# A change to a kernel

A Trainium2 kernel in raw Bass. Each change is traced through the code before it is run; then its result is given, and at the end why.

## The inputs

From the reference program:

~~~python
kernel_name = 'mk_seq_postln_d2_jaxref_r8_52eb91'
~~~

The reference program's inputs, by name, type and shape:

~~~text
L0_attn_x: float32 [2, 2048, 256]
L0_attn_w_qkv: float32 [768, 256]
L0_attn_w_swiglu: float32 [2048, 256]
L0_attn_w_out: float32 [256, 1024]
L0_ffn_W_base: float32 [256, 256]
L0_ffn_b_base: float32 [256]
L0_ffn_A_s: float32 [256, 16]
L0_ffn_B_s: float32 [16, 256]
L0_ffn_A_r: float32 [6, 256, 16]
L0_ffn_B_r: float32 [6, 16, 256]
L0_ffn_W_router: float32 [256, 6]
L0_ffn_b_router: float32 [6]
L1_attn_in_proj_w: float32 [512, 256]
L1_attn_gate_proj_w: float32 [512, 256]
L1_attn_out_proj_w: float32 [256, 512]
L1_attn_conv_w: float32 [512, 4]
L1_attn_conv_b: float32 [512]
L1_attn_dt_w: float32 [8, 64]
L1_attn_dt_b: float32 [8]
L1_attn_A_log: float32 [8, 64]
L1_attn_Bp: float32 [8, 64]
L1_attn_Cp: float32 [8, 64]
L1_attn_Dp: float32 [8, 64]
L1_ffn_gate_weight: float32 [8, 256]
L1_ffn_w_gate: float32 [8, 176, 256]
L1_ffn_w_up: float32 [8, 176, 256]
L1_ffn_w_down: float32 [8, 256, 176]
L1_ffn_sw_gate: float32 [352, 256]
L1_ffn_sw_up: float32 [352, 256]
L1_ffn_sw_down: float32 [256, 352]
~~~

## The kernel

This version passes the check below. Parts that the changes do not touch are left out, as marked.

~~~python
from contextlib import ExitStack
import numpy as np
import concourse.bass as bass
from concourse import mybir
ALU = mybir.AluOpType
ACT = mybir.ActivationFunctionType
F32 = mybir.dt.float32
F16 = mybir.dt.float16
BF16 = mybir.dt.bfloat16
U32 = mybir.dt.uint32
AX_X = mybir.AxisListType.X
P = 128
B, S, D = 2, 2048, 256
N = 512
CH = S // N
TT = N // P
KD = D // P
DFF = 1024
E0, R0 = 6, 16
ER = E0 * R0
HL = ER + E0 + R0
INNER, NH, DCONV = 512, 8, 4
CT = INNER // P
E1, F1, FS = 8, 176, 352
HID = E1 * F1 + FS
M0 = FS % P
SH = -(-FS // P)
RT = E1 * F1 // P
EPS_RMS, EPS_LN = 1.1920929e-07, 1e-05
WS = 256.0
IWS = 1.0 / WS
G = 8
NEG = -3.0e38
HT0 = DFF // P
HT1 = SH + RT
NB, NBL = 4, 2
HR = 4
W_PARTS = [("qkv", KD * 3 * D), ("swi", KD * 2 * DFF), ("wo", HT0 * D), ("lora_a", KD * HL),
           ("base", KD * D), ("lora_b", D), ("inp", KD * INNER), ("gatep", KD * INNER), ("outp", CT * D),
           ("eg", KD * (HID + E1)), ("eu", KD * HID), ("ed", HT1 * D)]
W_AT = {}
W_COLS = 0
# ... lines 43 to 45 left out
PIECES = 11
PC = -(-W_COLS // PIECES)
S_PARTS = [("conv_w", CT * DCONV), ("conv_b", CT), ("A_log", CT), ("Bp", CT), ("Cp", CT), ("Dp", CT), ("dt_b", CT),
           ("dt_w", CT * P), ("b_router", E0)]
S_AT = {}
S_COLS = 0
# ... lines 52 to 54 left out
C_PARTS = [("ident", P), ("iota", G), ("sel_q", 2 * P), ("sel_g", HL), ("sel_cw", RT * P)]
C_AT = {}
C_COLS = 0
# ... lines 58 to 64 left out
    def put(name, k, width, column_of):
        for m in range(width):
            for part in range(3):
                c[part * G + column_of(m), C_AT[name][0] + k * width + m] = 1.0
# ... lines 69 to 74 left out
def light1(s):
    return ([("rms", s, 0), ("xn", s, 0), ("double", s, 0), ("T", s, 0)] + [("qkv", s, j) for j in range(6)]
            + [("sumsq", s, 0), ("rqk", s, 0), ("spread", s, 0), ("qkn", s, 0), ("qkn", s, 1),
               ("cum", s, 0), ("inv", s, 0), ("inv", s, 1), ("cum", s, 1), ("y", s, 0), ("inv", s, 2), ("inv", s, 3), ("y", s, 1)])
def light2(s, more):
    return ([("ln", s, 0), ("norm", s, 0), ("T", s, 1), ("h112", s, 0), ("route", s, 0), ("soft", s, 0),
             ("spread", s, 1), ("hw", s, 0), ("out", s, 1), ("ln", s, 1), ("norm", s, 1), ("T", s, 2)]
            + [("pj", s, 0)] + [x for j in range(1, CT) for x in (("pj", s, j), ("silu", s, j - 1))]
            + [("silu", s, CT - 1)] + [("dt", s, j) for j in range(CT)] + [("softplus", s, j) for j in range(CT)]
            + [("ct", s, 0)]
            + [x for j in range(1, CT) for x in (("ct", s, j), ("comb", s, j - 1))] + [("comb", s, CT - 1)] + [("load", s, 0)] * more
            + [("out", s, 2), ("ln", s, 2), ("norm", s, 2), ("T", s, 3)])
def ffn0(s):
    return [("f0", s, i) for i in range(HT0 + 2)]
def ffn1(s):
    f = [("f1", s, i) for i in range(HT1 + 2)]
    return f[:1] + [("route", s, 1)] + f[1:2] + [("soft", s, 1)] + f[2:3] + [("spread", s, 2)] + f[3:]
def end(s):
    return [("ln", s, 3), ("norm", s, 3), ("store", s, 0)]
def merge(runs, *chains):
    out, done = [], [0, 0]
    for k, n in enumerate(runs):
        out += chains[k % 2][done[k % 2]:done[k % 2] + n]
        done[k % 2] += n
    assert done == [len(c) for c in chains], (done, [len(c) for c in chains])
    return out
def round_of(runs, more):
    return merge(runs, ffn0(0) + light2(0, more) + ffn1(0) + end(0) + (light1(0) if more else []),
                 light1(1) + ffn0(1) + light2(1, more) + ffn1(1) + end(1))
def with_pieces(order, after):
    out = []
    for k, step in enumerate(order):
        out.append(step)
        out += [("piece", 0, j) for j in after if after[j] == k + 1]
    return out
RUNS = {"body": [0, 1, 3, 2, 2, 1, 4, 1, 2, 2, 1, 5, 2, 1, 1, 1, 1, 2, 1, 2, 1, 5, 3, 1, 1, 2, 4, 1, 3, 1, 2, 1, 3,
# ... lines 111 to 116 left out
PRO = ([("load", 0, 0), ("consts", 0, 0), ("fetch", 0, 0), ("load", 1, 0), ("fetch", 0, 1)] + light1(0)[:2] + [("prep", 0, 0)]
       + light1(0)[2:])
SCHEDULE = {"pro": with_pieces(PRO, {0: 10, 1: 11, 2: 18}),
            "first": with_pieces(round_of(RUNS["body"], True), {3: 1, 4: 2, 5: 6, 6: 7, 7: 10, 8: 16, 9: 44, 10: 46}),
            "body": round_of(RUNS["body"], True), "epi": round_of(RUNS["epi"], False)}
REGIONS = ("pro", "first", "body", "epi")
def tiles_of(name, i):
    if name == "T":
        return [(k, "light") for k in range(KD)]
    if name in ("qkv", "sumsq", "spread", "qkn", "route", "h112", "hw", "pj", "dt"):
        return [(0, "light")]
    if name == "ct":
        return [("gate", "light")]
    if name == "out":
# ... lines 131 to 140 left out
class Banks:
    def __init__(self):
        self.place, self.totals, self.base, self.last = {}, {}, {}, {}
        before = {b: 0 for b in range(8)}
        for region in REGIONS:
# ... lines 146 to 148 left out
            for name, s, i in SCHEDULE[region]:
                for tile, where in tiles_of(name, i):
# ... lines 151 to 160 left out
                    used[b] += 1
            self.totals[region], self.base[region], self.last[region] = used, dict(before), last
            times = CH - 2 if region == "body" else 1
            before = {b: before[b] + times * used[b] for b in range(8)}
def hidden_index():
    first, n = {}, {}
    for region in SCHEDULE:
        n[region] = 0
        for name, s, i in SCHEDULE[region]:
            if name in ("f0", "f1") and i == 0:
                first[region, name, s] = n[region]
                n[region] += HT0 if name == "f0" else HT1
    return first, n["body"]
class Signal:
    def __init__(self, sem, name, per):
        self.name, self.per = name, per
        self.sems = [sem(f"{name}{s}") for s in range(B)]
        self.n = [0] * B
    def __getitem__(self, s):
        return self.sems[s]
    def at(self, c, j):
        it, ahead = c
        return it * self.per + (ahead * self.per + j)
    def start(self, s):
        assert self.n[s] in (0, self.per), (self.name, self.n)
        self.n[s] = 0
    def one(self, s):
        self.n[s] += 1
        return 1
    def last(self, s, c):
        return self.at(c, self.n[s])
def bass_two_postnorm_layers(nc, x, wpack, small, const, out):
# ... lines 193 to 195 left out
    with ExitStack() as ctx:
        def sb(name, shape, dt=F32):
            return ctx.enter_context(nc.sbuf_tensor(name, shape, dt))
        def sem(name):
            return ctx.enter_context(nc.semaphore(name))
        def sems(name):
            return [sem(f"{name}{s}") for s in range(B)]
        bank = [ctx.enter_context(nc.psum_tensor(f"bank{b}", [P, N], F32)) for b in range(8)]
# ... lines 204 to 214 left out
        BC = sb("BC", [P, CT])
        Dh = sb("Dh", [P, CT])
        negA = sb("negA", [P, CT])
        tok = [sb(f"tok{s}", [P, TT, D]) for s in range(B)]
        xTh = [sb(f"xTh{s}", [P, KD, N], F16) for s in range(B)]
        xTl = [sb(f"xTl{s}", [P, KD, N], F16) for s in range(B)]
        slot = [sb(f"slot{s}", [P, 10, N]) for s in range(B)]
        xin = [slot[s][:, 8:10, :].rearrange("p a (t d) -> p (a t) d", d=D) for s in range(B)]
        cTh = [sb(f"cTh{s}", [P, CT, N], F16) for s in range(B)]
        cTl = [sb(f"cTl{s}", [P, CT, N], F16) for s in range(B)]
        hwh, hwl = sb("hwh", [P, N], F16), sb("hwl", [P, N], F16)
        HIST = DCONV - 1
        pj = [sb(f"pj{s}", [P, CT, HIST + N]) for s in range(B)]
        partsT = [sb(f"partsT{s}", [3 * G, N], BF16) for s in range(B)]
        small8 = [sb(f"small8{s}", [P, TT, G]) for s in range(B)]
# ... lines 230 to 238 left out
        mv = [sb(f"mv{s}", [P, TT, 2]) for s in range(B)]
        carry0 = [sb(f"carry0{s}", [P, 2 * KD]) for s in range(B)]
        carry1 = [sb(f"carry1{s}", [P, CT]) for s in range(B)]
        sg = sb("sg", [P, 2, N])
        h32 = sb("h32", [P, 2, N])
        hTh = sb("hTh", [P, HR, N], F16)
        hTl = sb("hTl", [P, HR, N], F16)
        sm_stat = [sb(f"sm_stat{s}", [P, 3, TT]) for s in range(B)]
        full = [sem(f"bank_full{b}") for b in range(8)]
        piece_in = [sem(f"piece_in{j}") for j in range(2)]
        consts_in, ident_ok, consts_ok = sem("consts_in"), sem("ident_ok"), sem("consts_ok")
        filled_ok = sem("filled_ok")
        piece_hi, piece_lo = sem("piece_hi"), sem("piece_lo")
        prep_a, prep_p, prep_v = sem("prep_a"), sem("prep_p"), sem("prep_v")
        silu_ok, h_ok = sem("silu_ok"), sem("h_ok")
        h_hi, h_lo, down_ok = sem("h_hi"), sem("h_lo"), sem("down_ok")
        x_in, stored = Signal(sem, "x_in", 16), Signal(sem, "stored", 16)
        squares = Signal(sem, "squares", 1)
        rstd = Signal(sem, "rstd", 5)
        var = Signal(sem, "var", 4)
        normed = Signal(sem, "normed", 5)
        x2 = Signal(sem, "x2", 1)
        xT_hi, xT_lo = Signal(sem, "xT_hi", 8), Signal(sem, "xT_lo", 8)
        qkv_in = Signal(sem, "qkv_in", 6)
        sq_in = Signal(sem, "sq_in", 4)
        sumsq_in = Signal(sem, "sumsq_in", 2)
        ms_qk, rqk_ok = Signal(sem, "ms_qk", 1), Signal(sem, "rqk_ok", 1)
        parts_ok = Signal(sem, "parts_ok", 3)
        partsT_ok = Signal(sem, "partsT_ok", 3)
        qk_normed = Signal(sem, "qk_normed", 4)
        qk_exp = Signal(sem, "qk_exp", 4)
        den_ok, y_ok = Signal(sem, "den_ok", 4), Signal(sem, "y_ok", 2)
        c_hi, c_lo = Signal(sem, "c_hi", 6), Signal(sem, "c_lo", 6)
        logits = Signal(sem, "logits", 2)
        soft_in, soft_exp = Signal(sem, "soft_in", 2), Signal(sem, "soft_exp", 2)
        g_in = Signal(sem, "g_in", 1)
        h_in, hw_ok = Signal(sem, "h_in", 1), Signal(sem, "hw_ok", 1)
        hw_hi, hw_lo = Signal(sem, "hw_hi", 1), Signal(sem, "hw_lo", 1)
        pj_in, tap0 = Signal(sem, "pj_in", 4), Signal(sem, "tap0", 4)
        conv_ok, X_ok = Signal(sem, "conv_ok", 4), Signal(sem, "X_ok", 4)
        dt_abs, dt_exp, dt_ln = Signal(sem, "dt_abs", 4), Signal(sem, "dt_exp", 4), Signal(sem, "dt_ln", 4)
        dt_pos, dt_ok = Signal(sem, "dt_pos", 4), Signal(sem, "dt_ok", 4)
        decay_ok, drive_ok = Signal(sem, "decay_ok", 4), Signal(sem, "drive_ok", 4)
        tanh_ok, comb_ok = Signal(sem, "tanh_ok", 4), Signal(sem, "comb_ok", 4)
        own_v = Signal(sem, "own_v", 81)
        own_p = Signal(sem, "own_p", 5)
        hist_ok = [sem(f"hist_ok{s}") for s in range(B)]
        def wcols(part, k, width, a=0, n=None):
            at = W_AT[part][0] + k * width + a
            n = width if n is None else n
            return Wh[:, at:at + n], Wl[:, at:at + n]
        def expert_cols(part, k, i):
            extra = E1 if part == "eg" else 0
            if i == 0:
                return wcols(part, k, HID + extra, 0, M0 + extra)
            return wcols(part, k, HID + extra, M0 + extra + (i - 1) * P, P)
        def rows_of(name, i):
            return M0 if name == "f1" and i == 0 else P
        def pieces_to(part):
            at, n = W_AT[part]
            return -(-(at + n) // PC)
        def selcols(part, k, width):
            at = C_AT[part][0] - P - G + k * width
            return sel[0:3 * G, at:at + width]
        def smc(part, a=0, n=None):
            at, w = S_AT[part]
            return sm[:, at + a:at + a + (w - a if n is None else n)]
        LIGHT1 = {"rms", "xn", "double", "qkv", "sumsq", "rqk", "qkn", "cum", "inv", "y"}
        def chunk(region, it, name, s, i):
            ahead = name == "load" or (s == 0 and (name in LIGHT1 or (name in ("T", "spread") and i == 0)))
            return (0, 0) if region == "pro" else (it, int(ahead))
        class Place:
            def __init__(self, region, it, name, s, i):
                self.region, self.it, self.name, self.s, self.i = region, it, name, s, i
                self.c = chunk(region, it, name, s, i)
            def bank(self, tile=0):
                return banks.place[self.region, self.name, self.s, self.i, tile][0]
            def filled(self, tile=0):
                b, n, _ = banks.place[self.region, self.name, self.s, self.i, tile]
                n += banks.base[self.region][b] + 1
                if self.region == "body":
                    per = banks.totals["body"][b]
                    return self.it * per + (n - per)
                return n
            def number(self, i, name=None):
                return hidden_first[self.region, name or self.name, self.s] + i
            def tile(self, i, back=0, name=None):
                n = self.number(i, name) - back + 1
                return self.it * HB + (max(n, 0) if self.region == "first" else n) + 1
            def used(self, tile=0):
                b, _, last = banks.place[self.region, self.name, self.s, self.i, tile]
                if last is not None:
                    return readers(self.region, self.it, last)
                before = {"pro": None, "first": "pro", "body": "body", "epi": "body"}[self.region]
                if before is None or b not in banks.last[before]:
                    return []
                return readers(before, self.it, banks.last[before][b], 1)
        def readers(region, it, tile, back=0):
# ... lines 337 to 342 left out
            if name == "T":
                found = [(xT_hi, 2 * i + which + 1), (xT_lo, 2 * i + which + 1)]
            elif name == "ct":
                found = [(tanh_ok, i + 1)]
            elif name in ("f0", "f1"):
                found = [(var, 1 if name == "f0" else 4)]
            else:
                found = [{"qkv": (qkv_in, i + 1), "sumsq": (ms_qk, 1), "spread": (partsT_ok, i + 1),
                          "qkn": (qk_normed, 2 * i + 2), "route": (logits, i + 1), "h112": (h_in, 1),
                          "hw": (hw_ok, 1), "out": (var, i + 1), "pj": (pj_in, i + 1), "dt": (dt_pos, i + 1)}[name]]
            return [(signal[s], signal.at(c, j)) for signal, j in found]
        def walk(engine, steps):
            for region in REGIONS:
                if region == "body":
                    with engine.Fori(1, CH - 1) as it:
                        for name, s, i in SCHEDULE[region]:
                            if name in steps:
                                steps[name](Place(region, it, name, s, i), s, i)
                else:
                    for name, s, i in SCHEDULE[region]:
                        if name in steps:
                            steps[name](Place(region, CH - 1 if region == "epi" else 0, name, s, i), s, i)
        block = ctx.enter_context(nc.Block())
        @block.sync
        def _(sp):
            def load(at, s, i):
                if at.region != "pro":
                    sp.wait_ge(comb_ok[s], comb_ok.at((at.it, 0), CT))
                src = x[s][bass.ds((at.c[0] + at.c[1]) * N, N), :].rearrange("(t p) d -> p t d", p=P)
                sp.dma_start(xin[s], src).then_inc(x_in[s], 16)
            def store(at, s, i):
                sp.wait_ge(normed[s], normed.at(at.c, 5))
                dst = out[s][bass.ds((at.c[0] + at.c[1]) * N, N), :].rearrange("(t p) d -> p t d", p=P)
                sp.dma_start(dst, tok[s][:]).then_inc(stored[s], 16)
            def fetch(at, s, j):
                a, n = j * PC, min(PC, W_COLS - j * PC)
                stage = pj[j % 2][:].rearrange("p a n -> p (a n)")
                sp.dma_start(stage[:, 0:n], wpack[:, a:a + n]).then_inc(piece_in[j % 2], 16)
            def piece(at, s, j):
                if j + 2 < PIECES:
                    sp.wait_ge(piece_hi, j + 1)
                    sp.wait_ge(piece_lo, j + 1)
                    fetch(at, s, j + 2)
            def consts(at, s, i):
                stage = slot[1][:, 0:5, :].rearrange("p a n -> p (a n)")
                sp.dma_start(stage[:, 0:C_COLS], const).then_inc(consts_in, 16)
                sp.dma_start(sm[:], small).then_inc(consts_in, 16)
            walk(sp, {"consts": consts, "load": load, "store": store, "fetch": fetch, "piece": piece})
            for s in range(B):
                sp.wait_ge(stored[s], stored.at((CH, 0), 0))
        @block.tensor
        def _(pe):
            def mm3(dst, lhs, rhs, first, last):
                pe.matmul(dst, lhs[0], rhs[0], start=first, stop=False, skip_group_check=True)
                pe.matmul(dst, lhs[0], rhs[1], start=False, stop=False, skip_group_check=True)
                return pe.matmul(dst, lhs[1], rhs[0], start=False, stop=last, skip_group_check=True)
            def weights(at, part):
                if at.region in ("pro", "first"):
                    pe.wait_ge(piece_hi, pieces_to(part))
                    pe.wait_ge(piece_lo, pieces_to(part))
            def xT(s, k, t=None):
                c = slice(0, N) if t is None else slice(t * P, (t + 1) * P)
                return xTh[s][:, k, c], xTl[s][:, k, c]
            def T(at, s, t):
                pe.wait_ge(normed[s], normed.at(at.c, t + 1))
                if at.region == "pro":
                    pe.wait_ge(ident_ok, 1)
                src = slot[s][:, 0:2, :].rearrange("p a (t d) -> p (a t) d", d=D) if t == 0 else tok[s]
                for k in range(KD):
                    for reader, n in at.used(k):
                        pe.wait_ge(reader, n)
                    b = at.bank(k)
                    for tt in range(TT):
                        mm = pe.transpose(bank[b][:, tt * P:(tt + 1) * P], src[:, tt, k * P:(k + 1) * P], ident[:])
                    mm.then_inc(full[b], 1)
            def project(at, tile, part, width, a, m, s, turned=None):
                for reader, n in at.used(tile):
                    pe.wait_ge(reader, n)
                b = at.bank(tile)
                for k in range(KD):
                    if turned is not None:
                        pe.wait_ge(xT_hi[s], xT_hi.at(at.c, 2 * turned + k + 1))
                        pe.wait_ge(xT_lo[s], xT_lo.at(at.c, 2 * turned + k + 1))
                    mm = mm3(bank[b][0:m, :], wcols(part, k, width, a, m), xT(s, k), k == 0, k == KD - 1)
                mm.then_inc(full[b], 1)
            def qkv(at, s, j):
                if j == 0:
                    weights(at, "qkv")
                project(at, 0, "qkv", 3 * D, j * P, P, s, 0 if j == 0 else None)
            def sumsq(at, s, i):
                for reader, n in at.used():
                    pe.wait_ge(reader, n)
                b = at.bank()
                for j in range(2):
                    pe.wait_ge(sumsq_in[s], sumsq_in.at(at.c, j + 1))
                    for t in range(TT):
                        mm = pe.matmul(bank[b][:, t * G + j:t * G + j + 1], slot[s][:, 6 + 2 * j, t * P:(t + 1) * P],
                                       ones[:], start=True, stop=True)
                mm.then_inc(full[b], 1)
            def spread(at, s, e):
                for reader, n in at.used():
                    pe.wait_ge(reader, n)
                b = at.bank()
                pe.wait_ge(parts_ok[s], parts_ok.at(at.c, e + 1))
                dst = bank[b][:].bitcast(BF16)
                for t in range(TT):
                    src = parts[s][:, t, :, :].rearrange("p a g -> p (a g)")
                    mm = pe.transpose(dst[0:3 * G, t * P:(t + 1) * P], src, identb[:])
                mm.then_inc(full[b], 1)
            def select(at, tile, part, k, width, s, e):
                for reader, n in at.used(tile):
                    pe.wait_ge(reader, n)
                b = at.bank(tile)
                pe.wait_ge(partsT_ok[s], partsT_ok.at(at.c, e + 1))
                pe.matmul(bank[b][0:width, :], selcols(part, k, width), partsT[s][:], start=True,
                          stop=True).then_inc(full[b], 1)
            def qkn(at, s, j):
                select(at, 0, "sel_q", j, P, s, 0)
            def swiglu(at, s, i):
# ... lines 462 to 498 left out
                pe.wait_ge(h_hi, at.tile(j))
                pe.wait_ge(h_lo, at.tile(j))
# ... lines 501 to 520 left out
            def h112(at, s, i):
                weights(at, "lora_a")
                project(at, 0, "lora_a", HL, 0, HL, s, 1)
            def hw(at, s, i):
                select(at, 0, "sel_g", 0, HL, s, 1)
            def outp(at, s, m):
                weights(at, "lora_b" if m == 1 else "outp")
                for h in range(2):
                    for reader, n in at.used(h):
                        pe.wait_ge(reader, n)
                for k in range(KD + 1 if m == 1 else CT):
                    if m == 1 and k == KD:
                        pe.wait_ge(hw_hi[s], hw_hi.at(at.c, 1))
                        pe.wait_ge(hw_lo[s], hw_lo.at(at.c, 1))
                    if m == 2:
                        pe.wait_ge(c_hi[s], c_hi.at(at.c, 3 + k))
                        pe.wait_ge(c_lo[s], c_lo.at(at.c, 3 + k))
                    last = k == (KD if m == 1 else CT - 1)
                    for t in range(TT):
                        b = at.bank(t // 2)
# ... lines 541 to 551 left out
            def pjs(at, s, j):
                if j == 0:
                    weights(at, "inp")
                project(at, 0, "inp", INNER, j * P, P, s, 2 if j == 0 else None)
            def dts(at, s, j):
                for reader, n in at.used():
                    pe.wait_ge(reader, n)
                b = at.bank()
                pe.wait_ge(X_ok[s], X_ok.at(at.c, j + 1))
                pe.matmul(bank[b][:], smc("dt_w", j * P, P), slot[s][:, j, :], start=True, stop=True).then_inc(full[b], 1)
            def ct(at, s, j):
                weights(at, "gatep")
                project(at, "gate", "gatep", INNER, j * P, P, s)
            pe.sem_inc(down_ok, 1)
            walk(pe, {"T": T, "qkv": qkv, "sumsq": sumsq, "spread": spread, "qkn": qkn, "f0": swiglu, "f1": swiglu,
                      "route": route, "h112": h112, "hw": hw, "out": outp, "pj": pjs, "dt": dts, "ct": ct})
        @block.scalar
        def _(act):
            def piece(at, s, j):
                a, n = j * PC, min(PC, W_COLS - j * PC)
                act.wait_ge(piece_in[j % 2], 16 * (j // 2 + 1))
                stage = pj[j % 2][:].rearrange("p a n -> p (a n)")
                act.activation(Wh[:, a:a + n], stage[:, 0:n], ACT.Copy, scale=WS).then_inc(piece_hi, 1)
            def rms(at, s, i):
                act.wait_ge(x_in[s], x_in.at(at.c, 16))
                for t in range(TT):
                    ins = act.activation(slot[s][:, 2 + t, 0:D], xin[s][:, t, :], ACT.Square, scale=D ** -0.5,
                                         accum_out=stat[s][:, 0, t:t + 1])
                ins.then_inc(squares[s], 1)
            def T(at, s, t):
                for k in range(KD):
                    act.wait_ge(full[at.bank(k)], at.filled(k))
                    act.activation(xTh[s][:, k, :], bank[at.bank(k)][:], ACT.Copy).then_inc(xT_hi[s], 1)
            def qkv(at, s, j):
                act.wait_ge(full[at.bank()], at.filled())
                act.activation(slot[s][:, j, :], bank[at.bank()][:], ACT.Copy, scale=IWS).then_inc(qkv_in[s], 1)
                if j < 2 * KD:
                    if j == KD:
                        act.wait_ge(x2[s], x2.at(at.c, 1))
                    act.wait_ge(qkv_in[s], qkv_in.at(at.c, j + 1))
                    act.activation(slot[s][:, 6 + j, :], slot[s][:, j, :], ACT.Square).then_inc(sq_in[s], 1)
            def spread(at, s, e):
                act.wait_ge(full[at.bank()], at.filled())
                src = bank[at.bank()][:].bitcast(BF16)[0:3 * G, 0:N]
                act.activation(partsT[s][:], src, ACT.Copy).then_inc(partsT_ok[s], 1)
            def qkn(at, s, j):
                for a in range(2 * j, 2 * j + 2):
                    act.wait_ge(qk_normed[s], qk_normed.at(at.c, a + 1))
                    v = slot[s][:, a, :]
                    act.activation(v, v, ACT.Exp, scale=1.0 if j == 0 else -1.0).then_inc(qk_exp[s], 1)
            def y(at, s, j):
                act.wait_ge(y_ok[s], y_ok.at(at.c, j + 1))
                act.activation(cTh[s][:, j, :], slot[s][:, 2 + j, :], ACT.Copy).then_inc(c_hi[s], 1)
            def swiglu(at, s, i):
                tiles = HT1 if at.name == "f1" else HT0
                if i < tiles:
# ... lines 608 to 610 left out
                    if at.name == "f1" and i == 0:
                        act.activation(slot[s][0:M0 + E1, 0, :], g[0:M0 + E1, :], ACT.Copy,
                                       scale=IWS).then_inc(g_in[s], 1)
                    act.wait_ge(h_ok, at.tile(i, 2))
                    r = (at.number(i)) % 2
                    act.activation(sg[0:m, r, :], g[0:m, :], ACT.Silu, scale=IWS).then_inc(silu_ok, 1)
                j = i - 1
                if 0 <= j < tiles:
                    m = rows_of(at.name, j)
                    act.wait_ge(h_ok, at.tile(j))
                    act.wait_ge(down_ok, at.tile(j, HR))
                    n = at.number(j)
                    act.activation(hTh[0:m, n % HR, :], h32[0:m, n % 2, :], ACT.Copy).then_inc(h_hi, 1)
            def route(at, s, m):
                act.wait_ge(soft_in[s], soft_in.at(at.c, m + 1))
                act.activation(prob[s][:], prob[s][:], ACT.Exp).then_inc(soft_exp[s], 1)
            def h112(at, s, i):
                act.wait_ge(full[at.bank()], at.filled())
                act.activation(slot[s][0:HL, 0, :], bank[at.bank()][0:HL, :], ACT.Copy,
                               scale=IWS).then_inc(h_in[s], 1)
            def hw(at, s, i):
                act.wait_ge(hw_ok[s], hw_ok.at(at.c, 1))
                act.activation(hwh[0:HL, :], slot[s][0:HL, 0, :], ACT.Copy).then_inc(hw_hi[s], 1)
            def pjs(at, s, j):
                act.wait_ge(hist_ok[s], at.it + 1)
                act.wait_ge(full[at.bank()], at.filled())
                act.activation(pj[s][:, j, HIST:], bank[at.bank()][:], ACT.Copy, scale=IWS).then_inc(pj_in[s], 1)
                act.wait_ge(pj_in[s], pj_in.at(at.c, j + 1))
                act.activation(slot[s][:, j, :], pj[s][:, j, 0:N], ACT.Identity, bias=smc("conv_b", j, 1),
                               scale=smc("conv_w", j * DCONV, 1)).then_inc(tap0[s], 1)
            def silu(at, s, j):
                act.wait_ge(conv_ok[s], conv_ok.at(at.c, j + 1))
                v = slot[s][:, j, :]
                act.activation(v, v, ACT.Silu).then_inc(X_ok[s], 1)
            def dts(at, s, j):
                act.wait_ge(full[at.bank()], at.filled())
                v = slot[s][:, 4 + j, :]
                act.activation(v, bank[at.bank()][:], ACT.Abs, bias=smc("dt_b", j, 1)).then_inc(dt_abs[s], 1)
                act.wait_ge(dt_abs[s], dt_abs.at(at.c, j + 1))
                act.activation(v, v, ACT.Exp, scale=-1.0).then_inc(dt_exp[s], 1)
            def softplus(at, s, j):
                act.wait_ge(dt_exp[s], dt_exp.at(at.c, j + 1))
                v = slot[s][:, 4 + j, :]
                act.activation(v, v, ACT.Ln, bias=1.0).then_inc(dt_ln[s], 1)
            def ct(at, s, j):
                if j < 2:
                    gate(at, s, j)
                act.wait_ge(dt_ok[s], dt_ok.at(at.c, j + 1))
                act.activation(pj[s][:, j, HIST:], slot[s][:, 4 + j, :], ACT.Exp,
                               scale=negA[:, j:j + 1]).then_inc(decay_ok[s], 1)
                if j >= 2:
                    act.wait_ge(comb_ok[s], comb_ok.at(at.c, j - 1))
                    gate(at, s, j)
            def gate(at, s, j):
                act.wait_ge(full[at.bank("gate")], at.filled("gate"))
                act.activation(slot[s][:, 8 + j % 2, :], bank[at.bank("gate")][:], ACT.Tanh,
                               scale=0.5 * IWS).then_inc(tanh_ok[s], 1)
            def comb(at, s, j):
                act.wait_ge(comb_ok[s], comb_ok.at(at.c, j + 1))
                act.activation(cTh[s][:, j, :], slot[s][:, j, :], ACT.Copy).then_inc(c_hi[s], 1)
            def prep(at, s, i):
                act.wait_ge(consts_in, 32)
                act.activation(negA[:], smc("A_log"), ACT.Exp).then_inc(prep_a, 1)
                act.wait_ge(consts_ok, 1)
            act.sem_inc(silu_ok, 1)
            act.sem_inc(h_hi, 1)
            walk(act, dict(piece=piece, prep=prep, rms=rms, T=T, qkv=qkv, spread=spread, qkn=qkn, y=y, f0=swiglu, f1=swiglu,
                           route=route, h112=h112, hw=hw, pj=pjs, silu=silu, dt=dts, softplus=softplus, ct=ct, comb=comb))
        @block.vector
        def _(dve):
            def pause(s):
                dve.memset(idle[:, s:s + 1], 0.0)
            def piece(at, s, j):
                a, n = j * PC, min(PC, W_COLS - j * PC)
                dve.wait_ge(piece_in[j % 2], 16 * (j // 2 + 1))
                dve.wait_ge(piece_hi, j + 1)
                stage = pj[j % 2][:].rearrange("p a n -> p (a n)")
                dve.scalar_tensor_tensor(out=Wl[:, a:a + n], in0=stage[:, 0:n], scalar=WS, in1=Wh[:, a:a + n],
                                         op0=ALU.mult, op1=ALU.subtract).then_inc(piece_lo, 1)
                if j == PIECES - 1:
                    dve.wait_ge(piece_lo, PIECES)
                    for s in range(B):
                        dve.memset(pj[s][:, :, 0:HIST], 0.0).then_inc(hist_ok[s], 1)
            def xn(at, s, i):
                own_v.start(s)
                dve.wait_ge(x_in[s], x_in.at(at.c, 16))
                dve.wait_ge(rstd[s], rstd.at(at.c, 1))
                dst = slot[s][:, 0:2, :].rearrange("p a (t d) -> p (a t) d", d=D)
                for t in range(TT):
                    ins = dve.tensor_scalar(dst[:, t, :], xin[s][:, t, :], stat[s][:, 2, t:t + 1], None, ALU.mult)
                ins.then_inc(normed[s], 1)
            def T(at, s, t):
                for k in range(KD):
                    dve.wait_ge(full[at.bank(k)], at.filled(k))
                    src = bank[at.bank(k)]
                    dve.wait_ge(xT_hi[s], xT_hi.at(at.c, 2 * t + k + 1))
                    dve.tensor_tensor(xTl[s][:, k, :], src[:], xTh[s][:, k, :],
                                      ALU.subtract).then_inc(xT_lo[s], 1)
            def sumsq(at, s, i):
                dve.wait_ge(full[at.bank()], at.filled())
                src = bank[at.bank()][:, 0:TT * G].rearrange("p (t g) -> p t g", g=G)
                dve.tensor_scalar(rest[s][:, :, 0:2], src[:, :, 0:2], 1.0 / D, EPS_RMS, ALU.mult,
                                  ALU.add).then_inc(ms_qk[s], 1)
            def spread(at, s, e):
# ... lines 715 to 726 left out
            def qkn(at, s, j):
                dve.wait_ge(full[at.bank()], at.filled())
                src = bank[at.bank()]
                for a in range(2 * j, 2 * j + 2):
                    dve.wait_ge(qkv_in[s], qkv_in.at(at.c, a + 1))
                    v = slot[s][:, a, :]
                    dve.tensor_tensor(v, v, src[:], ALU.mult).then_inc(qk_normed[s], 1)
            def cum(at, s, j):
                dve.wait_ge(qk_exp[s], qk_exp.at(at.c, j + 1))
                dve.wait_ge(qkv_in[s], qkv_in.at(at.c, 5 + j))
                w, q, v = slot[s][:, j, :], slot[s][:, 2 + j, :], slot[s][:, 4 + j, :]
                sum_wv, sum_w = slot[s][:, 6 + j, :], slot[s][:, 8 + j, :]
                dve.tensor_tensor(v, v, w, ALU.mult).then_inc(own_v[s], own_v.one(s))
                dve.wait_ge(own_v[s], own_v.last(s, at.c))
                dve.tensor_tensor_scan(sum_wv, v, zero[:].to_broadcast([P, N]), carry0[s][:, j:j + 1], ALU.add, ALU.add).then_inc(own_v[s], own_v.one(s))
# ... lines 742 to 744 left out
                dve.wait_ge(qk_exp[s], qk_exp.at(at.c, 3 + j))
                dve.scalar_tensor_tensor(out=q, in0=q, scalar=1.0, in1=sum_w, op0=ALU.add, op1=ALU.mult).then_inc(own_v[s], own_v.one(s))
                last = slot[s][:, 6 + j:10:2, N - 1]
                dve.tensor_copy(carry0[s][:, j:j + 3:2], last).then_inc(own_v[s], own_v.one(s))
            def inv(at, s, h):
                dve.wait_ge(own_v[s], own_v.last(s, at.c))
                q = slot[s][:, 2 + h // 2, (h % 2) * (N // 2):(h % 2 + 1) * (N // 2)]
                dve.reciprocal(q, q).then_inc(den_ok[s], 1)
            def ln(at, s, n):
                if n == 0:
                    dve.wait_ge(x2[s], x2.at(at.c, 1))
                if n in (0, 3):
                    tiles = HT0 if n == 0 else HT1
                    dve.wait_ge(down_ok, at.tile(tiles - 1, name="f0" if n == 0 else "f1"))
                out = Place(at.region, at.it, "out", s, n)
                for h in range(2):
# ... lines 761 to 765 left out
                    dve.scalar_tensor_tensor(out=z, in0=src[:].rearrange("p (t d) -> p t d", d=D),
                                             scalar=IWS, in1=z, op0=ALU.mult, op1=ALU.add).then_inc(own_v[s], own_v.one(s))
                dve.wait_ge(own_v[s], own_v.last(s, at.c))
                for t in range(TT):
# ... lines 770 to 776 left out
            def norm(at, s, n):
                dve.wait_ge(rstd[s], rstd.at(at.c, n + 2))
                for t in range(TT):
                    v = tok[s][:, t, :]
                    ins = dve.tensor_scalar(v, v, mv[s][:, t, 0:1], stat[s][:, 2, t:t + 1], ALU.subtract, ALU.mult)
                ins.then_inc(normed[s], 1)
            def route(at, s, m):
# ... lines 784 to 814 left out
            def soft(at, s, m):
# ... lines 816 to 822 left out
                dve.tensor_tensor(pr, pr, st[:, 1, :].unsqueeze(2).to_broadcast([P, TT, G]),
                                  ALU.mult).then_inc(own_v[s], own_v.one(s))
                dve.wait_ge(own_v[s], own_v.last(s, at.c))
                if m == 0:
                    dve.tensor_tensor(small8[s][:], pr, mask[s][:, 0, :, :], ALU.mult).then_inc(own_v[s], own_v.one(s))
                    dve.wait_ge(own_v[s], own_v.last(s, at.c))
                    dve.memset(small8[s][:, :, E0:E0 + 1], 1.0).then_inc(own_v[s], own_v.one(s))
                    dve.wait_ge(own_v[s], own_v.last(s, at.c))
                    return
                dve.tensor_tensor(pr, pr, mask[s][:, 0, :, :], ALU.mult).then_inc(own_v[s], own_v.one(s))
                dve.wait_ge(own_v[s], own_v.last(s, at.c))
                dve.tensor_reduce(st[:, 2, :], pr, AX_X, ALU.add).then_inc(own_v[s], own_v.one(s))
                dve.wait_ge(own_v[s], own_v.last(s, at.c))
                dve.tensor_scalar(st[:, 2, :], st[:, 2, :], 1e-20, None, ALU.add).then_inc(own_v[s], own_v.one(s))
                dve.wait_ge(own_v[s], own_v.last(s, at.c))
                dve.reciprocal(st[:, 1, :], st[:, 2, :]).then_inc(own_v[s], own_v.one(s))
                dve.wait_ge(own_v[s], own_v.last(s, at.c))
                dve.tensor_tensor(small8[s][:], pr,
                                  st[:, 1, :].unsqueeze(2).to_broadcast([P, TT, G]), ALU.mult).then_inc(own_v[s], own_v.one(s))
                dve.wait_ge(own_v[s], own_v.last(s, at.c))
            def hw(at, s, i):
                dve.wait_ge(full[at.bank()], at.filled())
                src = bank[at.bank()]
                dve.wait_ge(h_in[s], h_in.at(at.c, 1))
                v = slot[s][0:HL, 0, :]
                dve.tensor_tensor(v, v, src[0:HL, :], ALU.mult).then_inc(hw_ok[s], 1)
            def pjs(at, s, j):
                dve.wait_ge(tap0[s], tap0.at(at.c, j + 1))
                v = slot[s][:, j, :]
                for k in range(1, DCONV):
                    ins = dve.scalar_tensor_tensor(out=v, in0=pj[s][:, j, k:k + N],
                                                   scalar=smc("conv_w", j * DCONV + k, 1), in1=v, op0=ALU.mult,
                                                   op1=ALU.add)
                    if k < DCONV - 1:
                        ins.then_inc(own_v[s], own_v.one(s))
                        dve.wait_ge(own_v[s], own_v.last(s, at.c))
                ins.then_inc(conv_ok[s], 1)
                if j == CT - 1:
                    dve.tensor_copy(pj[s][:, :, 0:HIST], pj[s][:, :, N:N + HIST]).then_inc(hist_ok[s], 1)
            def dts(at, s, j):
                dve.wait_ge(full[at.bank()], at.filled())
                dve.wait_ge(dt_abs[s], dt_abs.at(at.c, j + 1))
                dve.wait_ge(hist_ok[s], at.it + 2)
                dve.tensor_scalar(pj[s][:, j, HIST:], bank[at.bank()][:], smc("dt_b", j, 1), 0.0, ALU.add,
                                  ALU.max).then_inc(dt_pos[s], 1)
            def ct(at, s, j):
                X, drive = slot[s][:, j, :], slot[s][:, 4 + j, :]
                dve.wait_ge(decay_ok[s], decay_ok.at(at.c, j + 1))
                dve.scalar_tensor_tensor(out=drive, in0=drive, scalar=BC[:, j:j + 1], in1=X, op0=ALU.mult,
                                         op1=ALU.mult).then_inc(drive_ok[s], 1)
                dve.wait_ge(drive_ok[s], drive_ok.at(at.c, j + 1))
                dve.tensor_tensor_scan(drive, pj[s][:, j, HIST:], drive,
                                       carry1[s][:, j:j + 1], ALU.mult, ALU.add).then_inc(own_v[s], own_v.one(s))
                dve.wait_ge(own_v[s], own_v.last(s, at.c))
                dve.tensor_copy(carry1[s][:, j:j + 1], drive[:, N - 1:N])
                dve.scalar_tensor_tensor(out=X, in0=X, scalar=Dh[:, j:j + 1], in1=drive,
                                         op0=ALU.mult, op1=ALU.add).then_inc(own_v[s], own_v.one(s))
                dve.wait_ge(own_v[s], own_v.last(s, at.c))
                dve.wait_ge(tanh_ok[s], tanh_ok.at(at.c, j + 1))
                dve.scalar_tensor_tensor(out=X, in0=slot[s][:, 8 + j % 2, :], scalar=1.0, in1=X, op0=ALU.add,
                                         op1=ALU.mult).then_inc(comb_ok[s], 1)
            def swiglu(at, s, i):
                one = at.name == "f1"
                if i >= (HT1 if one else HT0):
                    return
                m = rows_of(at.name, i)
                dve.wait_ge(silu_ok, at.tile(i))
                dve.wait_ge(h_hi, at.tile(i, 2))
                dve.wait_ge(h_lo, at.tile(i, 2))
                r = (at.number(i)) % 2
                h = h32[0:m, r, :]
                dve.wait_ge(full[at.bank("u")], at.filled("u"))
                ins = dve.scalar_tensor_tensor(out=h, in0=bank[at.bank("u")][0:m, :], scalar=IWS, in1=sg[0:m, r, :],
                                               op0=ALU.mult, op1=ALU.mult)
                if one and i >= SH:
                    ins.then_inc(own_v[s], own_v.one(s))
                    dve.wait_ge(own_v[s], own_v.last(s, at.c))
                    dve.wait_ge(full[at.bank("cw")], at.filled("cw"))
                    ins = dve.tensor_tensor(h, h, bank[at.bank("cw")][0:m, :], ALU.mult)
                ins.then_inc(h_ok, 1)
            def prep(at, s, i):
                dve.wait_ge(consts_in, 32)
                stage = slot[1][:, 0:5, :].rearrange("p a n -> p (a n)")
                dve.tensor_copy(ident[:], stage[:, 0:P]).then_inc(ident_ok, 1)
                dve.tensor_copy(identb[:], stage[:, 0:P])
                dve.tensor_copy(iota[:], stage[:, P:P + G])
                dve.tensor_copy(sel[:], stage[:, P + G:C_COLS]).then_inc(consts_ok, 1)
                dve.scalar_tensor_tensor(out=BC[:], in0=smc("Bp"), scalar=0.5, in1=smc("Cp"), op0=ALU.mult, op1=ALU.mult)
                dve.tensor_scalar(Dh[:], smc("Dp"), 0.5, None, ALU.mult)
                dve.wait_ge(prep_a, 1)
                dve.tensor_scalar(negA[:], negA[:], -1.0, None, ALU.mult).then_inc(prep_v, 1)
            dve.sem_inc(h_ok, 1)
            dve.memset(ones[:], 1.0)
            dve.memset(eps[:, 0, :], EPS_RMS)
            dve.memset(eps[:, 1, :], EPS_LN)
            dve.memset(neghalf[:], -0.5).then_inc(filled_ok, 1)
            dve.memset(hwh[:], 1.0)
            dve.memset(hwl[:], 0.0)
            dve.memset(zero[:], 0.0)
            for s in range(B):
# ... lines 923 to 926 left out
                dve.memset(carry1[s][:], 0.0)
            walk(dve, dict(piece=piece, prep=prep, xn=xn, T=T, sumsq=sumsq, spread=spread, qkn=qkn, cum=cum, inv=inv, ln=ln, norm=norm,
                           route=route, soft=soft, hw=hw, pj=pjs, dt=dts, ct=ct, f0=swiglu, f1=swiglu))
        @block.gpsimd
        def _(pool):
            def pause(s):
                pool.tensor_tensor(idle[:, B + s:B + s + 1], ones[:], ones[:], ALU.mult)
            def rms(at, s, i):
                own_p.start(s)
                pool.wait_ge(normed[s], normed.at(at.c, 0))
                pool.wait_ge(squares[s], squares.at(at.c, 1))
                st = stat[s]
                pool.tensor_tensor(st[:, 1, :], st[:, 0, :], eps[:, 0, :], ALU.add).then_inc(own_p[s], own_p.one(s))
                pool.wait_ge(own_p[s], own_p.last(s, at.c))
                pool.tensor_tensor(st[:, 2, :], st[:, 1, :], neghalf[:, 0:TT], ALU.pow).then_inc(rstd[s], 1)
            def double(at, s, i):
                pool.wait_ge(stored[s], stored.at(at.c, 0))
                pool.wait_ge(x_in[s], x_in.at(at.c, 16))
                pause(s)
                pool.tensor_scalar(tok[s][:], xin[s], 2.0, 1.0, ALU.mult, ALU.mult).then_inc(x2[s], 1)
            def sumsq(at, s, i):
                for j in range(2):
                    pool.wait_ge(sq_in[s], sq_in.at(at.c, 2 * j + 2))
                    a, b = slot[s][:, 6 + 2 * j, :], slot[s][:, 7 + 2 * j, :]
                    pool.tensor_tensor(a, a, b, ALU.add).then_inc(sumsq_in[s], 1)
            def rqk(at, s, i):
                pool.wait_ge(ms_qk[s], ms_qk.at(at.c, 1))
                half = neghalf[:].rearrange("p (t g) -> p t g", g=G)[:, :, 0:2]
                pool.tensor_tensor(small8[s][:, :, 0:2], rest[s][:, :, 0:2], half, ALU.pow).then_inc(rqk_ok[s], 1)
            def y(at, s, j):
                pool.wait_ge(den_ok[s], den_ok.at(at.c, 2 * j + 2))
                v = slot[s][:, 2 + j, :]
                pool.tensor_tensor(v, v, slot[s][:, 6 + j, :], ALU.mult).then_inc(y_ok[s], 1)
                pool.wait_ge(c_hi[s], c_hi.at(at.c, j + 1))
                pool.tensor_tensor(cTl[s][:, j, :], v, cTh[s][:, j, :], ALU.subtract).then_inc(c_lo[s], 1)
            def ln(at, s, n):
                pool.wait_ge(var[s], var.at(at.c, n + 1))
                st = stat[s]
                pool.tensor_tensor(st[:, 1, :], mv[s][:, :, 1], eps[:, 1, :], ALU.add).then_inc(own_p[s], own_p.one(s))
                pool.wait_ge(own_p[s], own_p.last(s, at.c))
                pool.tensor_tensor(st[:, 2, :], st[:, 1, :], neghalf[:, 0:TT], ALU.pow).then_inc(rstd[s], 1)
            def hw(at, s, i):
                pool.wait_ge(hw_hi[s], hw_hi.at(at.c, 1))
                pool.tensor_tensor(hwl[0:HL, :], slot[s][0:HL, 0, :], hwh[0:HL, :],
                                   ALU.subtract).then_inc(hw_lo[s], 1)
            def softplus(at, s, j):
                pool.wait_ge(dt_ln[s], dt_ln.at(at.c, j + 1))
                pool.wait_ge(dt_pos[s], dt_pos.at(at.c, j + 1))
                v = slot[s][:, 4 + j, :]
                pool.tensor_tensor(v, v, pj[s][:, j, HIST:], ALU.add).then_inc(dt_ok[s], 1)
            def comb(at, s, j):
                pool.wait_ge(c_hi[s], c_hi.at(at.c, 3 + j))
                pool.tensor_tensor(cTl[s][:, j, :], slot[s][:, j, :], cTh[s][:, j, :],
                                   ALU.subtract).then_inc(c_lo[s], 1)
            def swiglu(at, s, i):
                j = i - 1
                if not 0 <= j < (HT1 if at.name == "f1" else HT0):
                    return
                m = rows_of(at.name, j)
                pool.wait_ge(h_hi, at.tile(j))
                n = at.number(j)
                pool.tensor_tensor(hTl[0:m, n % HR, :], h32[0:m, n % 2, :], hTh[0:m, n % HR, :],
                                   ALU.subtract).then_inc(h_lo, 1)
            pool.sem_inc(h_lo, 1)
            pool.wait_ge(filled_ok, 1)
            walk(pool, dict(rms=rms, double=double, sumsq=sumsq, rqk=rqk, y=y, ln=ln, hw=hw, softplus=softplus, comb=comb,
                            f0=swiglu, f1=swiglu))
def _rows(w):
    k, m = w.shape
    t = -(-k // P)
    full = np.zeros((t * P, m), w.dtype)
    full[:k] = w
    return full.reshape(t, P, m).transpose(1, 0, 2).reshape(P, t * m)
def _laid_out(i):
    qkv = i["L0_attn_w_qkv"].T
    down = i["L1_ffn_sw_down"].T
    parts = {
        "qkv": _rows(np.concatenate([qkv[:, D:2 * D], qkv[:, :D], qkv[:, 2 * D:]], 1)),
        "swi": _rows(i["L0_attn_w_swiglu"].T),
        "wo": _rows(i["L0_attn_w_out"].T),
        "lora_a": _rows(np.concatenate([i["L0_ffn_A_r"].transpose(1, 0, 2).reshape(D, ER), i["L0_ffn_W_router"],
                                        i["L0_ffn_A_s"]], 1)),
        "base": _rows(i["L0_ffn_W_base"]),
        "lora_b": _rows(np.concatenate([i["L0_ffn_B_r"].reshape(ER, D), np.zeros((E0, D), np.float32), i["L0_ffn_B_s"],
                                        i["L0_ffn_b_base"][None]], 0)),
        "inp": _rows(i["L1_attn_in_proj_w"].T),
        "gatep": _rows(i["L1_attn_gate_proj_w"].T),
        "outp": _rows(i["L1_attn_out_proj_w"].T),
        "eg": _rows(np.concatenate([i["L1_ffn_sw_gate"][:M0], i["L1_ffn_gate_weight"], i["L1_ffn_sw_gate"][M0:],
                                    i["L1_ffn_w_gate"].reshape(-1, D)], 0).T),
        "eu": _rows(np.concatenate([i["L1_ffn_sw_up"], i["L1_ffn_w_up"].reshape(-1, D)], 0).T),
        "ed": _rows(np.concatenate([down[:M0], np.zeros((P - M0, D), np.float32), down[M0:],
                                    i["L1_ffn_w_down"].transpose(0, 2, 1).reshape(-1, D)], 0)),
    }
    wpack = np.concatenate([parts[n] for n, _ in W_PARTS], 1)
    def per_channel(v):
        return v.reshape(CT, P, -1).transpose(1, 0, 2).reshape(P, -1)
    hd = INNER // NH
    dt_w = np.zeros((CT, P, P), np.float32)
    for h in range(NH):
        c = h * hd
        rows = slice(c % P, c % P + hd)
        dt_w[c // P, rows, rows] = i["L1_attn_dt_w"][h][:, None]
    sparts = {
        "conv_w": per_channel(i["L1_attn_conv_w"]), "conv_b": per_channel(i["L1_attn_conv_b"]),
        "A_log": per_channel(i["L1_attn_A_log"]), "Bp": per_channel(i["L1_attn_Bp"]),
        "Cp": per_channel(i["L1_attn_Cp"]), "Dp": per_channel(i["L1_attn_Dp"]),
        "dt_b": per_channel(np.repeat(i["L1_attn_dt_b"], hd)),
        "dt_w": dt_w.transpose(1, 0, 2).reshape(P, CT * P),
        "b_router": np.broadcast_to(i["L0_ffn_b_router"], (P, E0)),
    }
# ... lines 1038 to 1040 left out
def kernel(**inputs):
# ... lines 1042 to 1046 left out
    args = [nc.dram_tensor(n, a.shape, mybir.dt.from_np(a.dtype), kind="ExternalInput").ap()
            for n, a in arrays.items()]
    args.append(nc.dram_tensor("out_0_dram", (B, S, D), F32, kind="ExternalOutput").ap())
# ... lines 1050 to 1054 left out
~~~

## The check

Each version is built for the chip and then run in the instruction-level simulator with its race detector on. The run must end, and the outputs must be finite and agree with the reference within bounds. A version can fail by a data race, a semaphore race, a deadlock, NaN or inf, wrong values, a read of memory that it has not written, or a refusal by the build. The simulator fills memory that was never written with NaN and refuses most reads of bytes that still belong to an earlier tile.

## Change 1, to the kernel above

~~~diff
--- before.py
+++ after.py
@@ -279,6 +279,7 @@
         dt_abs, dt_exp, dt_ln = Signal(sem, "dt_abs", 4), Signal(sem, "dt_exp", 4), Signal(sem, "dt_ln", 4)
         dt_pos, dt_ok = Signal(sem, "dt_pos", 4), Signal(sem, "dt_ok", 4)
         decay_ok, drive_ok = Signal(sem, "decay_ok", 4), Signal(sem, "drive_ok", 4)
+        DX_ok = Signal(sem, "DX_ok", 4)
         tanh_ok, comb_ok = Signal(sem, "tanh_ok", 4), Signal(sem, "comb_ok", 4)
         own_v = Signal(sem, "own_v", 81)
         own_p = Signal(sem, "own_p", 5)
@@ -661,6 +662,9 @@
                 if j >= 2:
                     act.wait_ge(comb_ok[s], comb_ok.at(at.c, j - 1))
                     gate(at, s, j)
+                act.wait_ge(drive_ok[s], drive_ok.at(at.c, j + 1))
+                v = slot[s][:, j, :]
+                act.activation(v, v, ACT.Copy, scale=Dh[:, j:j + 1]).then_inc(DX_ok[s], 1)
             def gate(at, s, j):
                 act.wait_ge(full[at.bank("gate")], at.filled("gate"))
                 act.activation(slot[s][:, 8 + j % 2, :], bank[at.bank("gate")][:], ACT.Tanh,
@@ -867,15 +871,13 @@
                                   ALU.max).then_inc(dt_pos[s], 1)
             def ct(at, s, j):
                 X, drive = slot[s][:, j, :], slot[s][:, 4 + j, :]
-                dve.wait_ge(decay_ok[s], decay_ok.at(at.c, j + 1))
-                dve.scalar_tensor_tensor(out=drive, in0=drive, scalar=BC[:, j:j + 1], in1=X, op0=ALU.mult,
-                                         op1=ALU.mult).then_inc(drive_ok[s], 1)
                 dve.wait_ge(drive_ok[s], drive_ok.at(at.c, j + 1))
                 dve.tensor_tensor_scan(drive, pj[s][:, j, HIST:], drive,
                                        carry1[s][:, j:j + 1], ALU.mult, ALU.add).then_inc(own_v[s], own_v.one(s))
                 dve.wait_ge(own_v[s], own_v.last(s, at.c))
                 dve.tensor_copy(carry1[s][:, j:j + 1], drive[:, N - 1:N])
-                dve.scalar_tensor_tensor(out=X, in0=X, scalar=Dh[:, j:j + 1], in1=drive,
+                dve.wait_ge(DX_ok[s], DX_ok.at(at.c, j + 1))
+                dve.scalar_tensor_tensor(out=X, in0=drive, scalar=BC[:, j:j + 1], in1=X,
                                          op0=ALU.mult, op1=ALU.add).then_inc(own_v[s], own_v.one(s))
                 dve.wait_ge(own_v[s], own_v.last(s, at.c))
                 dve.wait_ge(tanh_ok[s], tanh_ok.at(at.c, j + 1))
@@ -974,6 +976,10 @@
                 pool.wait_ge(dt_pos[s], dt_pos.at(at.c, j + 1))
                 v = slot[s][:, 4 + j, :]
                 pool.tensor_tensor(v, v, pj[s][:, j, HIST:], ALU.add).then_inc(dt_ok[s], 1)
+            def ct(at, s, j):
+                pool.wait_ge(decay_ok[s], decay_ok.at(at.c, j + 1))
+                v = slot[s][:, 4 + j, :]
+                pool.tensor_tensor(v, v, slot[s][:, j, :], ALU.mult).then_inc(drive_ok[s], 1)
             def comb(at, s, j):
                 pool.wait_ge(c_hi[s], c_hi.at(at.c, 3 + j))
                 pool.tensor_tensor(cTl[s][:, j, :], slot[s][:, j, :], cTh[s][:, j, :],
@@ -989,7 +995,7 @@
                                    ALU.subtract).then_inc(h_lo, 1)
             pool.sem_inc(h_lo, 1)
             pool.wait_ge(filled_ok, 1)
-            walk(pool, dict(rms=rms, double=double, sumsq=sumsq, rqk=rqk, y=y, ln=ln, hw=hw, softplus=softplus, comb=comb,
+            walk(pool, dict(rms=rms, double=double, sumsq=sumsq, rqk=rqk, y=y, ln=ln, hw=hw, softplus=softplus, ct=ct, comb=comb,
                             f0=swiglu, f1=swiglu))
 def _rows(w):
     k, m = w.shape
~~~

### Trace

1. The hunks, in order.
- Signal list: adds `DX_ok = Signal(sem, "DX_ok", 4)`, two semaphores.
- ACT `ct`: at its end adds a wait on `drive_ok` at j+1, then an in-place Copy of `slot[s][:, j, :]` with scale `Dh[:, j:j+1]`, which increments `DX_ok`.
- DVE `ct`: removes the wait on `decay_ok` and the `drive*BC*X` instruction that incremented `drive_ok`. Adds a wait on `DX_ok`, and changes the second operation to `X = drive*BC + X`.
- Pool: adds `ct`, which waits on `decay_ok`, multiplies slot 4+j by slot j in place and increments `drive_ok`.
- Pool `walk`: registers `ct=ct`.

2. Semaphore space. The single ones number 8 banks, 2 pieces, 14 named ones and 2 `hist_ok`, 26 in all. There are 45 Signals before the change at most, times B = 2, so adding one gives about 118. The core has 256, so room is ample. No SBUF or PSUM is added.

3. Do the semaphore values line up? `at(c, j)` is `it*4 + j`. In "first" it = 0, so Pool `ct` raises `drive_ok[s]` to 1..4 and ACT and DVE wait for 1..4. In the body at it = 1 the waits are 5..8. In the epilogue it = CH-1 = 3, so they are 13..16. Pool increments once per (s, j), and "ct" is absent from "pro". `DX_ok` has the same arithmetic, with ACT as its only producer. `drive_ok` also has one producer, because the DVE increment was removed in the same change. Here several waiters on a monotone semaphore, raised only by one engine's compute instructions, meet no ambiguous increment.

4. Does `own_v` still total 81 per chunk? The old DVE `ct` called `own_v.one(s)` for the scan and for the X operation, two per j. The removed instruction used `drive_ok`, not `own_v`. The new one again has two. The assertion in `start` is unaffected.

5. Could the new three-engine loop deadlock? The order printed in `light2` is ct0, ct1, comb0, ct2, comb1, ct3, comb2, comb3.
- ct0: ACT runs gate 0, waits `dt_ok` 1, writes decay and raises `decay_ok` to 1. Pool then multiplies and raises `drive_ok` to 1. ACT's trailing wait passes and `DX_ok` becomes 1. DVE scans, waits `DX_ok` 1 and `tanh_ok` 1, then raises `comb_ok` to 1.
- ct2: ACT issues decay 2 before waiting `comb_ok` 1, which DVE raised in ct0. Pool reaches ct2 after comb0, whose `c_hi` wait is met by ACT comb0, earlier on ACT. `drive_ok` 3 follows, then DX 2.
- ct3: the gate wait is `comb_ok` 2, raised by DVE ct1. DX 3 waits `drive_ok` 4, from Pool ct3, which needs only decay 3, issued before the gate on ACT.

6. Could steps of the other batch, merged between these, close a cycle? Every engine walks the same `SCHEDULE`. The new waits point only to work of the same step: ACT decay to Pool to ACT scale to DVE. Pool's printed preceding steps, such as `swiglu` waiting `h_hi` at `at.tile(j)`, wait on work of the same or an earlier step. ACT's `swiglu` waits `h_ok` and `down_ok` of earlier or same-step work. No printed wait reaches past the ct step, so no back edge appears. The exact `RUNS` interleaving is partly left out, but for the new waits any merge keeps this property.

7. Slot 4+j. Pool `softplus` writes it and raises `dt_ok`. ACT waits that, reads it for decay and raises `decay_ok`. Pool `ct` waits `decay_ok` before its in-place write. Both the ACT read and Pool's own earlier write are therefore complete by semaphore. This also covers the Q7 warning in the Trainium skill's GPSIMD page, which says consecutive Pool instructions are no barrier between cores. DVE's scan waits `drive_ok`, so it sees the completed product.

8. Slot j as read by Pool. The writer is ACT `silu`, which increments `X_ok`. PE `dts` waits `X_ok`, then raises `full`. ACT `dts` waits `full` before Abs, then Exp and Ln; `dt_ln` leads to Pool `softplus`. The silu write is hence ordered before Pool `ct` through real semaphores, not merely issue order.

9. Slot j as written by ACT's new Copy. Earlier readers are PE's dt matmul, closed by the `full` wait in ACT `dts`, and Pool's multiply, closed by `act.wait_ge(drive_ok[s], ...)`. DVE reads X only after `dve.wait_ge(DX_ok[s], ...)`. DVE's own later write of X is therefore after the ACT write, and ACT `comb` waits `comb_ok`. No two of these accesses are loose.

10. The scan's decay operand lost `dve.wait_ge(decay_ok...)`. Is `pj[s][:, j, HIST:]` still written first? `drive_ok` j+1 is raised by a Pool instruction which follows Pool's wait on `decay_ok` j+1. The order is transitive. The next writer of that region comes only after DVE has gone on to `comb_ok`, as before.

11. `Dh` is now read by ACT, and its writer in DVE `prep` has no increment. ACT `prep` waits only `consts_ok`, which is raised before the `Dh` instruction. Is the read loose? DVE later executes many instructions, among them conv with `conv_ok`, which ACT `silu` waits on before any ct. The Trainium skill's PSUM page states that the Vector queue is strict FIFO, and its VectorE page describes the pipeline emptying between operations, except for data visibility to an immediate next instruction. Here a long sequence with semaphore waits follows, including several `own_v` waits. `Dh` is complete well before `conv_ok`. `BC` stays a DVE-only read.

12. Carry and values. `carry1` starts at 0.0 and holds the last scan column. Formerly the state was BC times the recurrence; now it is the bare recurrence, with BC applied afterwards. BC is constant per partition and j, and the scan is linear: BC*h + Dh*X equals the old result. The carry copy takes unscaled `drive` before it is used, and nothing rescales `drive`, so chunks stay consistent. Rounding changes only in last fp32 bits.

13. The carry copy sits between the scan and the new operation. It reads `drive` after the `own_v` wait, and the following operation only reads `drive`, so no hazard arises.

14. Legality. Pool's multiply has SBUF fp32 operands only. DVE's two inputs both start at partition 0. ACT Copy with a `[P,1]` scale: the ScalarE page allows scale as a per-partition pointer, and `ACT.Exp` already uses `negA` that way; Copy's own operand handling is mentioned on the tables page without a ban on a pointer scale. A small build risk remains there.

15. Weighing: no count, order or value broke. The riskiest new access is ACT's in-place scale of slot j beside Pool's read, closed by `act.wait_ge(drive_ok[s], drive_ok.at(at.c, j + 1))`. The `Dh` read rests on DVE order plus `conv_ok`. The forecast is that the version will pass.

Verdict before the run: it passes the check (chance of passing: 88 in 100).

### Result

The version passed the check. It also gave the right result on a Trainium2 chip.

## Why change 1 passed

A near version deadlocked:

~~~text
DeadlockException: Deadlock detected!
simulate(): machine quiescent with 23 timeline(s) still parked — deadlock:
  core 0 I-10515: parked on SemWait { wait: SyncWait { sync_type: semaphore, id: 107, ant_name: Some("bank_full7"), wait_mode: sem_ge_imm, wait_value: Some(144), wait_reg: None }, receive_overhead_ns: 8 }
  core 0 I-15121: parked on SemWait { wait: SyncWait { sync_type: semaphore, id: 206, ant_name: Some("DX_ok0"), wait_mode: sem_ge_imm, wait_value: Some(15), wait_reg: None }, receive_overhead_ns: 7 }
[cut]
~~~

From that version to this one:

~~~diff
--- before.py
+++ after.py
@@ -660,12 +660,7 @@
                 act.activation(pj[s][:, j, HIST:], slot[s][:, 4 + j, :], ACT.Exp,
                                scale=negA[:, j:j + 1]).then_inc(decay_ok[s], 1)
-                if j > 0:
-                    weigh(s, j - 1, at)
-                if j == CT - 1:
-                    weigh(s, j, at)
                 if j >= 2:
                     act.wait_ge(comb_ok[s], comb_ok.at(at.c, j - 1))
                     gate(at, s, j)
-            def weigh(s, j, at):
                 act.wait_ge(drive_ok[s], drive_ok.at(at.c, j + 1))
                 v = slot[s][:, j, :]
~~~

The rule comes from the code: `walk` makes every engine follow one `SCHEDULE`, so a blocking wait is safe under any merge when its increment is issued in an earlier step, or in the same step with no cycle among that step's waits. The new chain could break that most easily where ACT supplies `X*Dh`. Here ACT's `ct` waits `drive_ok.at(at.c, j + 1)` and raises `DX_ok` in the same `ct` step in which DVE waits `DX_ok.at(at.c, j + 1)`. The gate wait before it asks only for `comb_ok` j-1, raised by DVE's `ct` j-2.

The near version ran `weigh(s, j - 1, at)` in ACT's next `ct`. Its I-15121 is parked on `DX_ok0` at 15 = 3*4 + 3, which is batch 0, epilogue, j = 2. That increment came only in ACT's `ct` 3. In one batch alone this works: ACT's comb1 needs only DX 2. The other batch's merged steps can lie between `ct` 2 and `ct` 3, and a wait there can need DVE work behind the blocked `ct` 2. I-10515, parked on `bank_full7` at 144, is likely part of that cycle; the message is cut and names neither engine. The epilogue's printed `RUNS` entry is left out, so the exact closing step is not shown. Earlier regions got through, as the value 15 shows.

The trace in hindsight. The forecast was right. Steps 5 and 6 decided it: new waits stay within one `ct` step, the property the near version lacked. One detail is false: step 11 says that ACT `prep` waits only `consts_ok`, but it also waits `consts_in` at 32. Neither wait covers the `Dh` write, so the conclusion stands. Recounted: 26 single semaphores, 45 Signals before the change, 118 in total after it; `drive_ok` reaches 1..4 in "first", 5..8 and 9..12 in the body's two iterations, and 13..16 in the epilogue; gate 3 waits `comb_ok` 2. Step 6's "any merge keeps this property" rests partly on left-out lines of `RUNS`, `Banks` and `readers`. Step 11 has no semaphore directly after the `Dh` write and infers completion from DVE order and the later `conv_ok`; simulator and chip gave no wrong result there, which does not prove the order. Step 14's doubt about Copy with a `[P,1]` scale is settled: it built and ran correctly on the chip.

To carry over. When part of a step's work moves to another engine in a schedule that merges two batches, check that its increment is issued in the same or an earlier scheduled step than the wait; tracing one batch alone does not show the cycle.
